# A change to a kernel

A Trainium2 kernel in raw Bass. Each change is traced through the code before it is run; then its result is given, and at the end why.

## The inputs

The reference program's inputs, by name, type and shape:

~~~text
x: float32 [2048, 256]
adj: float32 [2048, 2048]
L0_gnn_W_sa: float32 [256, 256]
L0_gnn_a_sa: float32 [1, 512]
L0_gnn_W_gcnb: float32 [256, 256]
L0_gnn_b_gcnb: float32 [256]
L0_gnn_Wa: float32 [1, 512]
L0_gnn_ba: float32 [1]
L0_gnn_Wb: float32 [1, 512]
L0_gnn_bb: float32 [1]
L0_ffn_ln1_g: float32 [256]
L0_ffn_ln1_b: float32 [256]
L0_ffn_ln2_g: float32 [256]
L0_ffn_ln2_b: float32 [256]
L0_ffn_wq: float32 [256, 256]
L0_ffn_bq: float32 [256]
L0_ffn_wk: float32 [256, 256]
L0_ffn_bk: float32 [256]
L0_ffn_wv: float32 [256, 256]
L0_ffn_bv: float32 [256]
L0_ffn_wo: float32 [256, 256]
L0_ffn_bo: float32 [256]
L0_ffn_router_w: float32 [256, 8]
L0_ffn_router_b: float32 [8]
L0_ffn_w1: float32 [8, 256, 1024]
L0_ffn_b1: float32 [8, 1024]
L0_ffn_w2: float32 [8, 1024, 256]
L0_ffn_b2: float32 [8, 256]
~~~

## The kernel

This version passes the check below. Parts that the changes do not touch are left out, as marked.

~~~python
from contextlib import ExitStack
import concourse.bass as bass
from concourse import mybir
ALU = mybir.AluOpType
ACT = mybir.ActivationFunctionType
AX = mybir.AxisListType
F32 = mybir.dt.float32
F16 = mybir.dt.float16
U32 = mybir.dt.uint32
P = 128
N, D = 2048, 256
T, KT = N // P, D // P
HEADS, DK = 8, 32
FF, EXPERTS, TOPK = 1024, 8, 2
FT = FF // P
CAP = -(-N * 16 // (10 * EXPERTS))
SLOTS = EXPERTS * CAP
SKIP = 2 * 4096
EPS = 1e-5
LEAK = 0.01
SCALE = 1.0 / float(DK) ** 0.5
QC = 512
PAIR = 2
BANK = 512
HROWS = 3 * DK
def gnn_moe_kernel(nc: bass.Bass, x, adj, W_sa, a_sa, W_gcnb, b_gcnb, Wa, ba, Wb, bb,
                   ln1_g, ln1_b, ln2_g, ln2_b, wq, bq, wk, bk, wv, bv, wo, bo,
                   router_w, router_b, w1, b1, w2, b2, out):
    with ExitStack() as ctx:
        def sb(name, shape, dt=F32):
            return ctx.enter_context(nc.sbuf_tensor(name, shape, dt))
        def sem(name):
            return ctx.enter_context(nc.semaphore(name))
        moe_in = nc.dram_tensor("moe_in", (SLOTS + 1, D), F32, kind="Internal").ap()
        moe_out = nc.dram_tensor("moe_out", (SLOTS + 1, D), F32, kind="Internal").ap()
        X = sb("X", [P, T, D])
        Z = sb("Z", [P, T, D])
        T3 = sb("T3", [P, KT * N])
        R1 = sb("R1", [P, 16384])
        R2 = sb("R2", [P, 12736])
        xT = T3[:, :].rearrange("p (k n) -> p k n", k=KT)
        adj_rows = R1[:, :].rearrange("p (b i n) -> p b i n", b=4, i=PAIR)
        stacks = R1[:, :].bitcast(F16).rearrange("p (s h n) -> p s h n", s=2, h=HEADS)
        q_stack, k_stack = stacks[:, 0], stacks[:, 1]
        NB = R1[:, 0:T * D].rearrange("p (t d) -> p t d", t=T)
        w1_sb = [R1[:, s * 4096:s * 4096 + 2048].rearrange("p (k f) -> p k f", k=KT) for s in range(4)]
        w2_sb = [R1[:, s * 4096 + 2048:(s + 1) * 4096].rearrange("p (f d) -> p f d", f=FT) for s in range(4)]
        HW = D + 1
        GW = D + 2
        H = R2[:, 0:T * HW].rearrange("p (t d) -> p t d", t=T)
        o = T * HW
        G = R2[:, o:o + T * GW].bitcast(F16).rearrange("p (s t d) -> p s t d", s=2, t=T)
        o += T * GW
        neg_sl = R2[:, o:o + N]
        neg_leak_sl = R2[:, o + N:o + 2 * N]
        assert o + 2 * N <= 12736
        V = R2[:, 0:T * D].rearrange("p (t d) -> p t d", t=T)
        PTK = 4
        PT = R2[:, 4096:4096 + PTK * 4 * QC].rearrange("p (s n) -> p s n", s=PTK)
        parts = R2[:, 4096:8192].bitcast(F16).rearrange("p (b s n) -> p b s n", b=2, s=2)
        H2 = R2[:, 0:T * D].rearrange("p (t d) -> p t d", t=T)
        hid = [R2[:, 4096 + b * FT * CAP:4096 + (b + 1) * FT * CAP].rearrange("p (f n) -> p f n", f=FT) for b in range(2)]
        o = 4096 + 2 * FT * CAP
        yrow = [R2[:, o + b * 1024:o + (b + 1) * 1024].rearrange("p (t d) -> p t d", t=4) for b in range(2)]
        assert o + 2048 <= 12736
        YG = R2[:, 4096:8192].rearrange("p (t d) -> p t d", t=T)
        xrow = [T3[:, b * 1024:(b + 1) * 1024].rearrange("p (t d) -> p t d", t=4) for b in range(2)]
        xeT = [T3[:, 2048 + b * KT * CAP:2048 + (b + 1) * KT * CAP].rearrange("p (k n) -> p k n", k=KT) for b in range(2)]
        WA, WB = D + 2, D + 4
        WG = sb("WG", [P, KT, WA + WB])
        wqkvo = sb("wqkvo", [P, 4, KT, D])
        rw = sb("rw", [P, KT, EXPERTS])
        rows = sb("rows", [P, 5, D])
        rb_bc = sb("rb_bc", [P, EXPERTS])
        gate_b = sb("gate_b", [P, 2])
        cols = sb("cols", [P, 4, KT])
        b1c = sb("b1c", [P, EXPERTS, FT])
        b2c = sb("b2c", [P, EXPERTS, KT])
        identf = sb("identf", [P, P])
# ... lines 80 to 103 left out
        yT = scratch[:, 2048:2048 + KT * CAP].rearrange("p (k n) -> p k n", k=KT)
# ... lines 105 to 109 left out
        def piece(at, words):
            return small[:, at * P:at * P + words]
# ... lines 112 to 128 left out
        wide = [ctx.enter_context(nc.psum_tensor(f"wide{i}", [P, 2 * BANK], F32)) for i in range(2)]
        B = [wide[i // 2][:, i % 2 * BANK:(i % 2 + 1) * BANK] for i in range(4)]
        B += [ctx.enter_context(nc.psum_tensor(f"B{i}", [P, BANK], F32))[:, :] for i in range(4, 8)]
        x_in = [sem(f"x_in{i}") for i in range(4)]
        adj_in = [sem(f"adj_in{i}") for i in range(4)]
        gnn_w_in, block_w_in, bias_in, experts_b_in = sem("gnn_w_in"), sem("block_w_in"), sem("bias_in"), sem("experts_b_in")
# ... lines 135 to 173 left out
        s_mm = sem("s_mm")
# ... lines 175 to 180 left out
        wo_done = sem("wo_done")
        x2_made = sem("x2_made")
        lg_done = sem("lg_done")
        sel_made = sem("sel_made")
        pos_done = sem("pos_done")
        slots_made = sem("slots_made")
        scattered = sem("scattered")
        w_in = [sem(f"w_in{i}") for i in range(4)]
        xe_in = [sem(f"xe_in{i}") for i in range(2)]
        xe_turned = sem("xe_turned")
        xe_kept = sem("xe_kept")
        f1_done = sem("f1_done")
        f1_kept = sem("f1_kept")
        f2_done = sem("f2_done")
        f2_kept = sem("f2_kept")
        y_turned = sem("y_turned")
        y_kept = sem("y_kept")
        y_out = [sem(f"y_out{i}") for i in range(2)]
        gathered = sem("gathered")
        summed = sem("summed")
        stored = sem("stored")
        xv = x.rearrange("(t p) d -> p t d", p=P)
        outv = out.rearrange("(t p) d -> p t d", p=P)
        CH = T // PAIR
        JP = T // 2
        UNITS = (HEADS // 4) * (N // QC)
        POOL_KT = (0, 1, 3, 4, 6, 7, 9, 10, 12, 13)
        PE_KT = (2, 5, 8, 11, 14, 15)
        POOL_OPS = len(POOL_KT) - 1
        STEPS = 4 * T
        PAIRS = 32
        RING = [("scores", i) for i in range(PAIRS)]
        for h in range(4):
            RING.insert(min(8 * (h + 1) + 2 + h, PAIRS + h), ("row", h))
        RING_STEPS = (1, 1, 5, 7, 8, 9, 13, 13, 16, 18, 19, 21, 21, 24, 26, 27, 28, 30, 32, 34, 35, 35, 37, 38,
                      40, 41, 44, 46, 47, 49, 49, 53, 53, 57, 57, 62)
        assert len(RING_STEPS) == len(RING)
        def ring_at(n):
            return [k for k in range(len(RING)) if RING_STEPS[k] == n]
        def ring_readers(u, k):
            if k < 2:
                u, k = u - 1, k + len(RING)
            if u < 0:
                return None
            kind, i = RING[k - 2]
            return (kind, PAIRS * u + i + 1) if kind == "scores" else (kind, 4 * u + i + 1)
        full = CAP // P
        rest = CAP - full * P
        tile_rows = [P] * full + [rest]
        def column(v):
            return v.rearrange("(k p) -> p k", p=P)
        block = ctx.enter_context(nc.Block())
        @block.sync
        def _(sp):
            with nc.allow_non_contiguous_dma(reason="small vectors"):
# ... lines 236 to 248 left out
                for c in range(CH):
# ... lines 250 to 259 left out
                    if c == 3:
# ... lines 261 to 263 left out
                        for e in range(EXPERTS):
                            sp.dma_start(b1c[:, e, :], column(b1[e])).then_inc(experts_b_in, 16)
                            sp.dma_start(b2c[:, e, :], column(b2[e])).then_inc(experts_b_in, 16)
                sp.wait_ge(const_made, 7)
                full_rows = (SLOTS + 1) // P * P
                sp.dma_start(moe_in[0:full_rows].rearrange("(t p) d -> p t d", p=P),
                             zeros[:, :].unsqueeze(1).to_broadcast((P, full_rows // P, D))).then_inc(moe_zeroed, 16)
                sp.dma_start(moe_in[full_rows:SLOTS + 1], zeros[0:SLOTS + 1 - full_rows, :]).then_inc(moe_zeroed, 16)
                sp.dma_start(moe_out[0:1], zeros[0:1, :]).then_inc(moe_zeroed, 16)
                for n in range(4):
                    s, g = n // 2, n % 2
                    sp.wait_ge(qk_hi, 4 * (n + 1))
                    sp.wait_ge(qk_lo, 4 * (n + 1))
                    for j in range(4):
                        for r, part in enumerate(((0, 0, 1), (0, 1, 0))[s]):
                            sp.dma_start(stacks[r * DK:(r + 1) * DK, s, 4 * g + j, :],
                                         parts[j * DK:(j + 1) * DK, n % 2, part, :]).then_inc(stacked[n % 2], 16)
                sp.wait_ge(s_mm, UNITS * STEPS)
                for e in range(4):
                    sp.dma_start(w1_sb[e], w1[e].rearrange("(k p) f -> p k f", p=P)).then_inc(w_in[e], 16)
                    sp.dma_start(w2_sb[e], w2[e].rearrange("(f p) d -> p f d", p=P)).then_inc(w_in[e], 16)
                sp.wait_ge(scattered, 16 * T)
                sp.wait_ge(lg_done, 1)
                def load_xe(e):
                    if e >= 2:
                        sp.wait_ge(xe_turned, 2 * (e - 1))
                    r = 1 + e * CAP
                    sp.dma_start(xrow[e % 2][:, 0:full, :],
                                 moe_in[r:r + full * P].rearrange("(t p) d -> p t d", p=P)).then_inc(xe_in[e % 2], 16)
                    sp.dma_start(xrow[e % 2][0:rest, full, :], moe_in[r + full * P:r + CAP]).then_inc(xe_in[e % 2], 16)
                load_xe(0)
                for e in range(EXPERTS):
                    if e + 1 < EXPERTS:
                        load_xe(e + 1)
                    sp.wait_ge(y_kept, 4 * (e + 1))
                    r = 1 + e * CAP
                    sp.dma_start(moe_out[r:r + full * P].rearrange("(t p) d -> p t d", p=P),
                                 yrow[e % 2][:, 0:full, :]).then_inc(y_out[e % 2], 16)
                    sp.dma_start(moe_out[r + full * P:r + CAP], yrow[e % 2][0:rest, full, :]).then_inc(y_out[e % 2], 16)
                    if e + 4 < EXPERTS:
                        sp.wait_ge(f2_done, KT * (e + 1))
                        sp.dma_start(w1_sb[e % 4], w1[e + 4].rearrange("(k p) f -> p k f", p=P)).then_inc(w_in[e % 4], 16)
                        sp.dma_start(w2_sb[e % 4], w2[e + 4].rearrange("(f p) d -> p f d", p=P)).then_inc(w_in[e % 4], 16)
                for i in range(4):
                    sp.wait_ge(summed, 4 * (i + 1))
                    sp.dma_start(outv[:, 4 * i:4 * i + 4, :], X[:, 4 * i:4 * i + 4, :]).then_inc(stored, 16)
                sp.wait_ge(stored, 64)
        @block.gpsimd
        def _(pool):
            nc.gpsimd.memset(identf[:, :], 0.0).then_inc(pool_step, 1)
            nc.gpsimd.memset(tri16[:, :], 1.0).then_inc(pool_step, 1)
            nc.gpsimd.memset(zeros[:, :], 0.0).then_inc(const_made, 1)
            nc.gpsimd.memset(ones16[:, :], 1.0).then_inc(const_made, 1)
            nc.gpsimd.memset(onesf[:, :], 1.0).then_inc(const_made, 1)
            nc.gpsimd.memset(half[:, :], -0.5).then_inc(const_made, 1)
            nc.gpsimd.iota(eid[:, :], [[1, EXPERTS]], base=0, channel_multiplier=0,
                           allow_small_or_imprecise_dtypes=True).then_inc(const_made, 1)
            nc.gpsimd.iota(eoff[:, :], [[CAP, EXPERTS]], base=0, channel_multiplier=0,
                           allow_small_or_imprecise_dtypes=True).then_inc(const_made, 1)
            pool.wait_ge(pool_step, 2)
            nc.gpsimd.affine_select(out=identf[:, :], in_=identf[:, :], compare_op=ALU.not_equal, fill=1.0,
                                    base=0, pattern=[[-1, P]], channel_multiplier=1).then_inc(pool_step, 1)
            nc.gpsimd.affine_select(out=tri16[:, :], in_=tri16[:, :], compare_op=ALU.is_ge, fill=0.0,
                                    base=0, pattern=[[1, P]], channel_multiplier=-1).then_inc(const_made, 1)
            pool.wait_ge(pool_step, 3)
            nc.gpsimd.tensor_copy(ident16[:, :], identf[:, :]).then_inc(const_made, 1)
            pool.wait_ge(const_made, 8)
            def inv_std(n):
                pool.wait_ge(var_made, n + 1)
                nc.gpsimd.tensor_tensor(rstd[:, :], veps[:, :], half[:, :], ALU.pow).then_inc(rstd_made, 1)
            for n in range(3):
                inv_std(n)
            for u in range(UNITS):
                for i in range(1, len(POOL_KT)):
                    kt = POOL_KT[i]
                    first = i == 1
                    if first and u > 0:
                        pool.wait_ge(den_done, u)
                    else:
                        pool.wait_ge(pool_summed, u * POOL_OPS + i - 1)
                    pool.wait_ge(p_made, STEPS * u + 4 * kt + 4)
                    nc.gpsimd.tensor_tensor(pool_sum, PT[:, POOL_KT[0] % PTK, :] if first else pool_sum,
                                            PT[:, kt % PTK, :], ALU.add).then_inc(pool_summed, 1)
            inv_std(3)
            pool.wait_ge(slots_made, 1)
            pool.wait_ge(moe_zeroed, 48)
            for t in range(T):
                pool.indirect_dma_start(moe_in[:, :], bass.IndirectOffsetOnAxis(ap=slot_s[:, t:t + 1], axis=0),
                                        H2[:, t, :], None, bounds_check=SLOTS, oob_is_err=False).then_inc(scattered, 16)
            for b in range(2):
                pool.wait_ge(y_out[b], 16 * EXPERTS)
            pool.wait_ge(f2_done, KT * EXPERTS)
            for t in range(T):
                pool.indirect_dma_start(YG[:, t, :], None, moe_out[:, :],
                                        bass.IndirectOffsetOnAxis(ap=slot_g[:, t:t + 1], axis=0),
                                        bounds_check=SLOTS, oob_is_err=False).then_inc(gathered, 16)
        @block.tensor
        def _(pe):
            mm = nc.tensor.matmul
            pe.wait_ge(const_made, 8)
            turn_n = [0]
            def turn_rows(src, ready0):
                for c in range(4):
                    pe.wait_ge(rows_ready, ready0 + 4 * (c + 1))
                    for k in range(KT):
                        i = turn_n[0]
                        if i >= 2:
                            pe.wait_ge(turned_kept, i - 1)
                        for j in range(4):
                            ins = nc.tensor.transpose(B[i % 2][:, j * P:(j + 1) * P],
                                                      src[:, 4 * c + j, k * P:(k + 1) * P], identf[:, :])
                        ins.then_inc(turned, 1)
                        turn_n[0] += 1
# ... lines 377 to 395 left out
            def turn_adj(c, jp):
                n = c * JP + jp
                if jp == 0:
                    pe.wait_ge(adj_in[c % 4], 16 * (c // 4 + 1))
                if n >= 4:
                    pe.wait_ge(adjT_kept, n - 3)
                    pe.wait_ge(e_masked, n - 3)
                for j in range(2):
                    for i in range(PAIR):
                        ins = nc.tensor.transpose(B[n % 4][:, (j * PAIR + i) * P:(j * PAIR + i + 1) * P],
                                                  adj_rows[:, c % 4, i, (2 * jp + j) * P:(2 * jp + j + 1) * P], identf[:, :])
                ins.then_inc(adjT_done, 1)
# ... lines 408 to 452 left out
            NC = N // QC
# ... lines 454 to 473 left out
            def scores(u, n):
                g, c = u // NC, u % NC
                kt, h = n // 4, n % 4
                m = STEPS * u + n
                if m >= 2:
                    pe.wait_ge(p_made, m - 1)
                mm(B[4 + m % 2], k_stack[0:HROWS + 1, 4 * g + h, kt * P:(kt + 1) * P],
                   q_stack[0:HROWS + 1, 4 * g + h, c * QC:(c + 1) * QC], start=True, stop=True).then_inc(s_mm, 1)
            def sum_rows(src, first, last):
                for h in range(4):
                    ins = mm(B[7][h * DK:(h + 1) * DK, :], onesf[:, :], src[:, h * QC:(h + 1) * QC], start=first, stop=last)
                return ins
            def weigh(u, kt):
                g = u // NC
                pe.wait_ge(p_made, STEPS * u + 4 * kt + 4)
                if kt == 0 and u > 0:
                    pe.wait_ge(ctx_saved, u)
# ... lines 491 to 498 left out
            def sum_p(u):
                pe.wait_ge(pool_summed, (u + 1) * POOL_OPS)
                sum_rows(pool_sum, False, True).then_inc(den_done, 1)
            pe.wait_ge(stacked[0], 16 * 24)
            pe.wait_ge(stacked[1], 16 * 24)
# ... lines 504 to 522 left out
            sum_p(UNITS - 1)
            pe.wait_ge(ctx_kept, UNITS)
            for t in range(T):
                if t >= 2:
# ... lines 527 to 534 left out
            for t in range(T):
                for k in range(KT):
                    ins = mm(B[2][:, t * EXPERTS:(t + 1) * EXPERTS], xT[:, k, t * P:(t + 1) * P], rw[:, k, :],
                             start=(k == 0), stop=(k == KT - 1))
            ins.then_inc(lg_done, 1)
            pe.wait_ge(sel_made, 1)
            mm(B[3][:, 0:T * EXPERTS], tri16[:, :], sel16[:, :, :].rearrange("p t e -> p (t e)"), start=True, stop=False)
            mm(B[3][:, 0:T * EXPERTS], ones16[:, :], pre16[:, :, :].rearrange("p t e -> p (t e)"),
               start=False, stop=True).then_inc(pos_done, 1)
            for e in range(EXPERTS):
                pe.wait_ge(xe_in[e % 2], 32 * (e // 2 + 1))
                for k in range(KT):
                    if e > 0:
                        pe.wait_ge(xe_kept, 2 * (e - 1) + k + 1)
                    for i, r in enumerate(tile_rows):
                        ins = nc.tensor.transpose(B[k][:, i * P:i * P + r], xrow[e % 2][0:r, i, k * P:(k + 1) * P],
                                                  identf[0:r, 0:r])
                    ins.then_inc(xe_turned, 1)
                pe.wait_ge(w_in[e % 4], 32 * (e // 4 + 1))
                pe.wait_ge(xe_kept, 2 * (e + 1))
                for f in range(FT):
                    m = e * FT + f
                    if m >= 2:
                        pe.wait_ge(f1_kept, m - 1)
                    for k in range(KT):
                        ins = mm(B[2 + m % 2][:, 0:CAP], w1_sb[e % 4][:, k, f * P:(f + 1) * P], xeT[e % 2][:, k, :],
                                 start=(k == 0), stop=(k == KT - 1))
                    ins.then_inc(f1_done, 1)
                for d in range(KT):
                    if e > 0:
                        pe.wait_ge(f2_kept, 2 * (e - 1) + d + 1)
                    for f in range(FT):
                        pe.wait_ge(f1_kept, e * FT + f + 1)
                        ins = mm(B[4 + d][:, 0:CAP], w2_sb[e % 4][:, f, d * P:(d + 1) * P], hid[e % 2][:, f, :],
                                 start=(f == 0), stop=(f == FT - 1))
                    ins.then_inc(f2_done, 1)
                pe.wait_ge(f2_kept, 2 * (e + 1))
                for i, r in enumerate(tile_rows):
                    m = 4 * e + i
                    if m >= 2:
                        pe.wait_ge(y_kept, m - 1)
                    for d in range(KT):
                        ins = nc.tensor.transpose(B[6 + m % 2][0:r, d * P:(d + 1) * P], yT[:, d, i * P:i * P + r], identf[:, :])
                    ins.then_inc(y_turned, 1)
        @block.scalar
        def _(act):
            act_n = [0]
            def link(ins):
                act_n[0] += 1
                ins.then_inc(act_step, 1)
                act.wait_ge(act_step, act_n[0])
            A = nc.scalar.activation
            def keep_turned(n0, scale_bias):
                for i in range(8):
                    c, k = i // KT, i % KT
                    act.wait_ge(turned, n0 + i + 1)
                    dst = xT[:, k, c * BANK:(c + 1) * BANK]
                    if scale_bias:
                        A(dst, B[(n0 + i) % 2][:, :], ACT.Identity, bias=cols[:, 1, k:k + 1], scale=cols[:, 0, k:k + 1]).then_inc(turned_kept, 1)
                    else:
                        A(dst, B[(n0 + i) % 2][:, :], ACT.Copy).then_inc(turned_kept, 1)
            keep_turned(0, False)
            for t in range(T):
                act.wait_ge(proj_done, t + 1)
                A(G[:, 0, t, :], B[4 + t % 2][:, 0:GW], ACT.Copy).then_inc(proj_act, 1)
            for c in range(4):
                act.wait_ge(sl_done, c + 1)
                A(neg_sl[:, c * BANK:(c + 1) * BANK], B[6 + c % 2][:, :], ACT.Copy, scale=-1.0).then_inc(act_step, 1)
                A(neg_leak_sl[:, c * BANK:(c + 1) * BANK], B[6 + c % 2][:, :], ACT.Copy, scale=-LEAK).then_inc(sl_kept, 1)
                act_n[0] += 1
            def gates(c):
                act.wait_ge(gate_v, c + 1)
                A(gt[:, :, 2:4], gt[:, :, 0:2], ACT.Exp, scale=-1.0).then_inc(gate_e, 1)
                act.wait_ge(gnn_v, c + 1)
                A(gv[:, :, 2, :], gv[:, :, 1, :], ACT.Exp, scale=-1.0).then_inc(gnn_e, 1)
            for c in range(CH):
                for jp in range(JP):
                    n = c * JP + jp
                    act.wait_ge(logit_made, 2 * (n + 1))
                    if n >= 2:
                        act.wait_ge(e_masked, n - 1)
                    A(ex[:, n % 2, :], tb[:, n % 2, :], ACT.Exp).then_inc(e_made, 1)
                    act.wait_ge(adjT_done, n + 1)
                    if n >= 3:
                        act.wait_ge(gnn_mm, n - 2)
                    A(Ab[:, n % 3, :], B[n % 4][:, :], ACT.Copy).then_inc(adjT_kept, 1)
                    if jp == 1 and c > 0:
                        gates(c - 1)
            gates(CH - 1)
            act.wait_ge(bias_in, 160)
            keep_turned(8, True)
            for n in range(4):
                for c in range(4):
                    act.wait_ge(qk_done, 4 * n + c + 1)
                    if n >= 2:
                        act.wait_ge(stacked[n % 2], 16 * 12)
                    A(parts[:, n % 2, 0, c * QC:(c + 1) * QC], B[2 + c % 2][:, :], ACT.Identity,
                      bias=cols[:, 2 + n // 2, n % 2:n % 2 + 1]).then_inc(qk_hi, 1)
            act.wait_ge(stacked[0], 16 * 24)
            act.wait_ge(stacked[1], 16 * 24)
            def place_max(u, h):
                g, c = u // NC, u % NC
                act.wait_ge(max_turned, 4 * u + h + 1)
                A(q_stack[HROWS:HROWS + 1, 4 * g + h, c * QC:(c + 1) * QC],
                  wide[RING.index(("row", h)) % 2][0:1, 0:QC], ACT.Copy).then_inc(max_placed, 1)
            NC = N // QC
            for h in range(4):
# ... lines 642 to 646 left out
            for m in range(UNITS * STEPS):
                u, kt, h = m // STEPS, m % STEPS // 4, m % 4
                if u + 1 < UNITS and m % STEPS in row_steps:
                    place_max(u + 1, row_steps[m % STEPS])
                act.wait_ge(s_mm, m + 1)
                if h == 0 and m >= 4 * PTK:
                    k0 = m // 4 - PTK
                    u0, kt0 = k0 // T, k0 % T
                    act.wait_ge(pv_done, k0 + 1)
                    if kt0 in POOL_KT:
                        act.wait_ge(pool_summed, u0 * POOL_OPS + max(POOL_KT.index(kt0), 1))
                A(PT[:, kt % PTK, h * QC:(h + 1) * QC], B[4 + m % 2], ACT.Exp, scale=SCALE).then_inc(p_made, 1)
            keep_turned(16, False)
            act.wait_ge(experts_b_in, 32 * EXPERTS)
            for e in range(EXPERTS):
                for f in range(FT):
                    m = e * FT + f
                    act.wait_ge(f1_done, m + 1)
                    if e >= 2:
                        act.wait_ge(f2_done, KT * (e - 1))
                    A(hid[e % 2][:, f, :], B[2 + m % 2][:, 0:CAP], ACT.Gelu, bias=b1c[:, e, f:f + 1]).then_inc(f1_kept, 1)
        @block.vector
        def _(dve):
            v = nc.vector
            n_step = [0]
            def step(ins):
                n_step[0] += 1
                ins.then_inc(dve_step, 1)
            def settle():
                dve.wait_ge(dve_step, n_step[0])
            def link(ins):
                step(ins)
                settle()
            norms = [0]
            def norm_stats(src, wait=None):
                for t in range(T):
                    if wait is not None:
                        wait(t)
                    step(v.bn_stats(stats[:, t, :], src[:, t, :]))
                settle()
                for t in range(T):
                    step(v.bn_aggr(mv[:, t, :], stats[:, t, :]))
                settle()
                v.tensor_scalar(veps[:, :], mv[:, :, 1], EPS, None, ALU.add).then_inc(var_made, 1)
                norms[0] += 1
                dve.wait_ge(rstd_made, norms[0])
            def normalise(dst, src, t):
                return v.tensor_scalar(dst[:, t, :], src[:, t, :], mv[:, t, 0:1], rstd[:, t:t + 1], ALU.subtract, ALU.mult)
# ... lines 695 to 709 left out
            for t in range(T):
# ... lines 711 to 714 left out
                step(v.tensor_tensor(u2[:, t, :], B[4 + t % 2][:, GW:GW + 2], gate_b[:, :], ALU.add))
                v.tensor_tensor(G[:, 1, t, :], B[4 + t % 2][:, 0:GW], G[:, 0, t, :], ALU.subtract).then_inc(proj_dve, 1)
            settle()
            step(v.tensor_scalar(neg_sr[:, 0, :], sc[:, :, 1], -1.0, None, ALU.mult))
# ... lines 719 to 739 left out
            def mask(n):
                dve.wait_ge(e_made, n + 1)
                dve.wait_ge(adjT_kept, n + 1)
                if n >= 3:
                    dve.wait_ge(gnn_mm, n - 2)
                v.tensor_tensor(Eb[:, n % 3, :], B[n % 4][:, :], ex[:, n % 2, :], ALU.mult).then_inc(e_masked, 1)
            def gate(c):
                t0 = c * PAIR
# ... lines 748 to 768 left out
            def add_gnn(c):
                t0 = c * PAIR
                dve.wait_ge(gnn_e, c + 1)
                link(v.tensor_scalar(gv[:, :, 2, :], gv[:, :, 2, :], 1.0, None, ALU.add))
                link(v.reciprocal(gv[:, :, 0, :], gv[:, :, 2, :]))
                step(v.tensor_tensor(X[:, t0:t0 + PAIR, :], X[:, t0:t0 + PAIR, :], gv[:, :, 0, :], ALU.add))
# ... lines 775 to 794 left out
            for n in range(4):
                for c in range(4):
                    dve.wait_ge(qk_hi, 4 * n + c + 1)
                    v.scalar_tensor_tensor(out=parts[:, n % 2, 1, c * QC:(c + 1) * QC], in0=B[2 + c % 2][:, :],
                                           scalar=cols[:, 2 + n // 2, n % 2:n % 2 + 1],
                                           in1=parts[:, n % 2, 0, c * QC:(c + 1) * QC],
                                           op0=ALU.add, op1=ALU.subtract).then_inc(qk_lo, 1)
            v.memset(k_stack[HROWS:HROWS + 1, :, :], 1.0).then_inc(ones_row, 1)
            for t in range(T):
                dve.wait_ge(v_done, t + 1)
                v.tensor_tensor(V[:, t, :], B[4 + t % 2][:, 0:D], rows[:, 1, :], ALU.add).then_inc(v_kept, 1)
            NC = N // QC
            def read_max(u, k):
# ... lines 808 to 814 left out
                if i % 8 == 7:
# ... lines 816 to 819 left out
                    if u > 0:
                        dve.wait_ge(max_turned, 4 * (u - 1) + h + 1)
                    v.tensor_scalar(nm16[:, hs], nm[:, hs], -1.0, None, ALU.mult).then_inc(negmax, 1)
            def save_ctx(u):
                g, c = u // NC, u % NC
                dve.wait_ge(pv_done, T * (u + 1))
                v.tensor_copy(xT[:, g, c * QC:(c + 1) * QC], B[6]).then_inc(ctx_saved, 1)
            def divide_ctx(u):
                g, c = u // NC, u % NC
                dve.wait_ge(den_done, u + 1)
                link(v.reciprocal(rden, B[7]))
                dve.wait_ge(ctx_saved, u + 1)
                part = xT[:, g, c * QC:(c + 1) * QC]
                v.tensor_tensor(part, part, rden, ALU.mult).then_inc(ctx_kept, 1)
            for k in range(len(RING)):
                read_max(0, k)
# ... lines 836 to 849 left out
            for t in range(T):
                dve.wait_ge(wo_done, t + 1)
                v.tensor_tensor(Z[:, t, :], B[t % 2][:, 0:D], Z[:, t, :], ALU.add).then_inc(x2_made, 1)
            dve.wait_ge(x2_made, T)
            norm_stats(Z)
# ... lines 855 to 860 left out
            for t in range(T):
                v.tensor_tensor(H2[:, t, :], H2[:, t, :], rows[:, 4, :], ALU.add).then_inc(rows_ready, 1)
            for t in range(T):
                step(v.tensor_tensor(X[:, t, :], X[:, t, :], Z[:, t, :], ALU.add))
            dve.wait_ge(lg_done, 1)
            for t in range(T):
                step(v.tensor_tensor(lg[:, t, :], B[2][:, t * EXPERTS:(t + 1) * EXPERTS], rb_bc[:, :], ALU.add))
# ... lines 868 to 896 left out
            settle()
            link(v.tensor_tensor(val[:, :, :], val[:, :, :], kept[:, :, :], ALU.mult))
            link(v.tensor_reduce(slot[:, :], val[:, :, :], AX.X, ALU.max))
            link(v.tensor_scalar(slot_off[:, :], slot[:, :], 0.0, float(SKIP), ALU.is_equal, ALU.mult))
            link(v.tensor_tensor(slot_sc[:, :], slot[:, :], slot_off[:, :], ALU.add))
            step(v.tensor_copy(slot_g[:, :], slot[:, :]))
            settle()
            v.tensor_copy(slot_s[:, :], slot_sc[:, :]).then_inc(slots_made, 1)
            def keep_xe(e):
                for k in range(KT):
                    dve.wait_ge(xe_turned, 2 * e + k + 1)
                    v.tensor_copy(xeT[e % 2][:, k, :], B[k][:, 0:CAP]).then_inc(xe_kept, 1)
            dve.wait_ge(experts_b_in, 32 * EXPERTS)
            for e in range(EXPERTS):
                keep_xe(e)
                for d in range(KT):
                    dve.wait_ge(f2_done, KT * e + d + 1)
                    if e > 0:
                        dve.wait_ge(y_turned, 4 * e)
                    v.tensor_scalar(yT[:, d, :], B[4 + d][:, 0:CAP], b2c[:, e, d:d + 1], None, ALU.add).then_inc(f2_kept, 1)
                for i, r in enumerate(tile_rows):
                    dve.wait_ge(y_turned, 4 * e + i + 1)
                    if e >= 2:
                        dve.wait_ge(y_out[e % 2], 32 * (e // 2))
                    v.tensor_copy(yrow[e % 2][0:r, i, :], B[6 + (4 * e + i) % 2][0:r, 0:D]).then_inc(y_kept, 1)
            dve.wait_ge(gathered, 16 * T)
            settle()
            for t in range(T):
                v.tensor_tensor(X[:, t, :], X[:, t, :], YG[:, t, :], ALU.add).then_inc(summed, 1)
_INS = ['x', 'adj', 'L0_gnn_W_sa', 'L0_gnn_a_sa', 'L0_gnn_W_gcnb', 'L0_gnn_b_gcnb', 'L0_gnn_Wa', 'L0_gnn_ba',
        'L0_gnn_Wb', 'L0_gnn_bb', 'L0_ffn_ln1_g', 'L0_ffn_ln1_b', 'L0_ffn_ln2_g', 'L0_ffn_ln2_b', 'L0_ffn_wq',
        'L0_ffn_bq', 'L0_ffn_wk', 'L0_ffn_bk', 'L0_ffn_wv', 'L0_ffn_bv', 'L0_ffn_wo', 'L0_ffn_bo',
        'L0_ffn_router_w', 'L0_ffn_router_b', 'L0_ffn_w1', 'L0_ffn_b1', 'L0_ffn_w2', 'L0_ffn_b2']
def kernel(**inputs):
    import numpy as _np
# ... lines 932 to 936 left out
    for name in _INS:
        a = _np.ascontiguousarray(inputs[name])
        arrays[f"in_{name}_dram"] = a
        args.append(nc.dram_tensor(f"in_{name}_dram", a.shape, _mybir.dt.from_np(a.dtype), kind="ExternalInput").ap())
    args.append(nc.dram_tensor("out_dram", (N, D), _mybir.dt.from_np(_np.dtype("float32")), kind="ExternalOutput").ap())
# ... lines 942 to 945 left out
~~~

## The check

Each version is built for the chip and then run in the instruction-level simulator with its race detector on. The run must end, and the outputs must be finite and agree with the reference within bounds. A version can fail by a data race, a semaphore race, a deadlock, NaN or inf, wrong values, a read of memory that it has not written, or a refusal by the build. The simulator fills memory that was never written with NaN and refuses most reads of bytes that still belong to an earlier tile.

## Change 1, to the kernel above

~~~diff
--- before.py
+++ after.py
@@ -15,6 +15,7 @@
 FT = FF // P
 CAP = -(-N * 16 // (10 * EXPERTS))
 SLOTS = EXPERTS * CAP
+WSCALE = 64.0
 SKIP = 2 * 4096
 EPS = 1e-5
 LEAK = 0.01
@@ -43,8 +44,10 @@
         stacks = R1[:, :].bitcast(F16).rearrange("p (s h n) -> p s h n", s=2, h=HEADS)
         q_stack, k_stack = stacks[:, 0], stacks[:, 1]
         NB = R1[:, 0:T * D].rearrange("p (t d) -> p t d", t=T)
-        w1_sb = [R1[:, s * 4096:s * 4096 + 2048].rearrange("p (k f) -> p k f", k=KT) for s in range(4)]
-        w2_sb = [R1[:, s * 4096 + 2048:(s + 1) * 4096].rearrange("p (f d) -> p f d", f=FT) for s in range(4)]
+        w_land = [R1[:, 8192 + b * 4096:8192 + (b + 1) * 4096] for b in range(2)]
+        w_split = [R1[:, o:o + 4096].bitcast(F16).rearrange("p (s n) -> p s n", s=2) for o in (4096, 0)]
+        w1_of = [w[:, :, 0:2048].rearrange("p s (k f) -> p s k f", k=KT) for w in w_split]
+        w2_of = [w[:, :, 2048:4096].rearrange("p s (f d) -> p s f d", f=FT) for w in w_split]
         HW = D + 1
         GW = D + 2
         H = R2[:, 0:T * HW].rearrange("p (t d) -> p t d", t=T)
@@ -58,14 +61,17 @@
         PTK = 4
         PT = R2[:, 4096:4096 + PTK * 4 * QC].rearrange("p (s n) -> p s n", s=PTK)
         parts = R2[:, 4096:8192].bitcast(F16).rearrange("p (b s n) -> p b s n", b=2, s=2)
-        H2 = R2[:, 0:T * D].rearrange("p (t d) -> p t d", t=T)
-        hid = [R2[:, 4096 + b * FT * CAP:4096 + (b + 1) * FT * CAP].rearrange("p (f n) -> p f n", f=FT) for b in range(2)]
-        o = 4096 + 2 * FT * CAP
+        H2 = R1[:, 0:T * D].rearrange("p (t d) -> p t d", t=T)
+        HIDN = FT * CAP
+        hid = [R2[:, b * HIDN:(b + 1) * HIDN].bitcast(F16).rearrange("p (s f n) -> p s f n", s=2, f=FT) for b in range(2)]
+        hid32 = [R2[:, 2 * HIDN + b * CAP:2 * HIDN + (b + 1) * CAP] for b in range(2)]
+        o = 2 * HIDN + 2 * CAP
         yrow = [R2[:, o + b * 1024:o + (b + 1) * 1024].rearrange("p (t d) -> p t d", t=4) for b in range(2)]
         assert o + 2048 <= 12736
-        YG = R2[:, 4096:8192].rearrange("p (t d) -> p t d", t=T)
+        YG = R1[:, 8192:12288].rearrange("p (t d) -> p t d", t=T)
         xrow = [T3[:, b * 1024:(b + 1) * 1024].rearrange("p (t d) -> p t d", t=4) for b in range(2)]
-        xeT = [T3[:, 2048 + b * KT * CAP:2048 + (b + 1) * KT * CAP].rearrange("p (k n) -> p k n", k=KT) for b in range(2)]
+        xeT = [T3[:, 2048 + b * KT * CAP:2048 + (b + 1) * KT * CAP].bitcast(F16).rearrange(
+            "p (s k n) -> p s k n", s=2, k=KT) for b in range(2)]
         WA, WB = D + 2, D + 4
         WG = sb("WG", [P, KT, WA + WB])
         wqkvo = sb("wqkvo", [P, 4, KT, D])
@@ -184,11 +190,16 @@
         sel_made = sem("sel_made")
         pos_done = sem("pos_done")
         slots_made = sem("slots_made")
-        scattered = sem("scattered")
-        w_in = [sem(f"w_in{i}") for i in range(4)]
+        scattered = [sem(f"scattered{i}") for i in range(4)]
+        w_in = [sem(f"w_in{i}") for i in range(2)]
+        w_hi = sem("w_hi")
+        w_lo = sem("w_lo")
+        hid_hi = sem("hid_hi")
+        hid_lo = sem("hid_lo")
+        xe_hi = sem("xe_hi")
         xe_in = [sem(f"xe_in{i}") for i in range(2)]
         xe_turned = sem("xe_turned")
-        xe_kept = sem("xe_kept")
+        xe_lo = sem("xe_lo")
         f1_done = sem("f1_done")
         f1_kept = sem("f1_kept")
         f2_done = sem("f2_done")
@@ -196,7 +207,7 @@
         y_turned = sem("y_turned")
         y_kept = sem("y_kept")
         y_out = [sem(f"y_out{i}") for i in range(2)]
-        gathered = sem("gathered")
+        gathered = [sem(f"gathered{i}") for i in range(4)]
         summed = sem("summed")
         stored = sem("stored")
         xv = x.rearrange("(t p) d -> p t d", p=P)
@@ -278,32 +289,41 @@
                         for r, part in enumerate(((0, 0, 1), (0, 1, 0))[s]):
                             sp.dma_start(stacks[r * DK:(r + 1) * DK, s, 4 * g + j, :],
                                          parts[j * DK:(j + 1) * DK, n % 2, part, :]).then_inc(stacked[n % 2], 16)
-                sp.wait_ge(s_mm, UNITS * STEPS)
-                for e in range(4):
-                    sp.dma_start(w1_sb[e], w1[e].rearrange("(k p) f -> p k f", p=P)).then_inc(w_in[e], 16)
-                    sp.dma_start(w2_sb[e], w2[e].rearrange("(f p) d -> p f d", p=P)).then_inc(w_in[e], 16)
-                sp.wait_ge(scattered, 16 * T)
-                sp.wait_ge(lg_done, 1)
+                def load_w(e):
+                    sp.dma_start(w_land[e % 2][:, 0:2048].rearrange("p (k f) -> p k f", k=KT),
+                                 w1[e].rearrange("(k p) f -> p k f", p=P)).then_inc(w_in[e % 2], 16)
+                    sp.dma_start(w_land[e % 2][:, 2048:4096].rearrange("p (f d) -> p f d", f=FT),
+                                 w2[e].rearrange("(f p) d -> p f d", p=P)).then_inc(w_in[e % 2], 16)
                 def load_xe(e):
-                    if e >= 2:
-                        sp.wait_ge(xe_turned, 2 * (e - 1))
                     r = 1 + e * CAP
                     sp.dma_start(xrow[e % 2][:, 0:full, :],
                                  moe_in[r:r + full * P].rearrange("(t p) d -> p t d", p=P)).then_inc(xe_in[e % 2], 16)
                     sp.dma_start(xrow[e % 2][0:rest, full, :], moe_in[r + full * P:r + CAP]).then_inc(xe_in[e % 2], 16)
-                load_xe(0)
-                for e in range(EXPERTS):
-                    if e + 1 < EXPERTS:
-                        load_xe(e + 1)
+                def store_y(e):
                     sp.wait_ge(y_kept, 4 * (e + 1))
                     r = 1 + e * CAP
                     sp.dma_start(moe_out[r:r + full * P].rearrange("(t p) d -> p t d", p=P),
                                  yrow[e % 2][:, 0:full, :]).then_inc(y_out[e % 2], 16)
                     sp.dma_start(moe_out[r + full * P:r + CAP], yrow[e % 2][0:rest, full, :]).then_inc(y_out[e % 2], 16)
-                    if e + 4 < EXPERTS:
-                        sp.wait_ge(f2_done, KT * (e + 1))
-                        sp.dma_start(w1_sb[e % 4], w1[e + 4].rearrange("(k p) f -> p k f", p=P)).then_inc(w_in[e % 4], 16)
-                        sp.dma_start(w2_sb[e % 4], w2[e + 4].rearrange("(f p) d -> p f d", p=P)).then_inc(w_in[e % 4], 16)
+                sp.wait_ge(s_mm, UNITS // 2 * STEPS)
+                load_w(0)
+                sp.wait_ge(s_mm, UNITS * STEPS)
+                load_w(1)
+                for i in range(4):
+                    sp.wait_ge(scattered[i], 16 * 4)
+                sp.wait_ge(lg_done, 1)
+                load_xe(0)
+                load_xe(1)
+                for e in range(EXPERTS):
+                    if e + 2 < EXPERTS:
+                        sp.wait_ge(w_hi, 4 * (e + 1))
+                        sp.wait_ge(w_lo, 4 * (e + 1))
+                        load_w(e + 2)
+                        sp.wait_ge(xe_turned, 2 * (e + 1))
+                        load_xe(e + 2)
+                    if e > 0:
+                        store_y(e - 1)
+                store_y(EXPERTS - 1)
                 for i in range(4):
                     sp.wait_ge(summed, 4 * (i + 1))
                     sp.dma_start(outv[:, 4 * i:4 * i + 4, :], X[:, 4 * i:4 * i + 4, :]).then_inc(stored, 16)
@@ -349,14 +369,15 @@
             pool.wait_ge(moe_zeroed, 48)
             for t in range(T):
                 pool.indirect_dma_start(moe_in[:, :], bass.IndirectOffsetOnAxis(ap=slot_s[:, t:t + 1], axis=0),
-                                        H2[:, t, :], None, bounds_check=SLOTS, oob_is_err=False).then_inc(scattered, 16)
+                                        H2[:, t, :], None, bounds_check=SLOTS, oob_is_err=False).then_inc(scattered[t // 4], 16)
             for b in range(2):
                 pool.wait_ge(y_out[b], 16 * EXPERTS)
-            pool.wait_ge(f2_done, KT * EXPERTS)
+            pool.wait_ge(w_hi, 4 * EXPERTS)
+            pool.wait_ge(w_lo, 4 * EXPERTS)
             for t in range(T):
                 pool.indirect_dma_start(YG[:, t, :], None, moe_out[:, :],
                                         bass.IndirectOffsetOnAxis(ap=slot_g[:, t:t + 1], axis=0),
-                                        bounds_check=SLOTS, oob_is_err=False).then_inc(gathered, 16)
+                                        bounds_check=SLOTS, oob_is_err=False).then_inc(gathered[t // 4], 16)
         @block.tensor
         def _(pe):
             mm = nc.tensor.matmul
@@ -541,41 +562,55 @@
             mm(B[3][:, 0:T * EXPERTS], tri16[:, :], sel16[:, :, :].rearrange("p t e -> p (t e)"), start=True, stop=False)
             mm(B[3][:, 0:T * EXPERTS], ones16[:, :], pre16[:, :, :].rearrange("p t e -> p (t e)"),
                start=False, stop=True).then_inc(pos_done, 1)
-            for e in range(EXPERTS):
+            PARTS = ((0, 0), (0, 1), (1, 0))
+            def turn_xe(e):
                 pe.wait_ge(xe_in[e % 2], 32 * (e // 2 + 1))
                 for k in range(KT):
                     if e > 0:
-                        pe.wait_ge(xe_kept, 2 * (e - 1) + k + 1)
+                        pe.wait_ge(xe_lo, 2 * (e - 1) + k + 1)
                     for i, r in enumerate(tile_rows):
                         ins = nc.tensor.transpose(B[k][:, i * P:i * P + r], xrow[e % 2][0:r, i, k * P:(k + 1) * P],
                                                   identf[0:r, 0:r])
                     ins.then_inc(xe_turned, 1)
-                pe.wait_ge(w_in[e % 4], 32 * (e // 4 + 1))
-                pe.wait_ge(xe_kept, 2 * (e + 1))
+            def turn_y(e, i):
+                pe.wait_ge(f2_kept, 2 * (e + 1))
+                m, r = 4 * e + i, tile_rows[i]
+                if m >= 2:
+                    pe.wait_ge(y_kept, m - 1)
+                for d in range(KT):
+                    ins = nc.tensor.transpose(B[6 + m % 2][0:r, d * P:(d + 1) * P], yT[:, d, i * P:i * P + r], identf[:, :])
+                ins.then_inc(y_turned, 1)
+            turn_xe(0)
+            for e in range(EXPERTS):
+                pe.wait_ge(w_hi, 4 * (e + 1))
+                pe.wait_ge(w_lo, 4 * (e + 1))
+                pe.wait_ge(xe_hi, 2 * (e + 1))
+                pe.wait_ge(xe_lo, 2 * (e + 1))
                 for f in range(FT):
                     m = e * FT + f
                     if m >= 2:
                         pe.wait_ge(f1_kept, m - 1)
-                    for k in range(KT):
-                        ins = mm(B[2 + m % 2][:, 0:CAP], w1_sb[e % 4][:, k, f * P:(f + 1) * P], xeT[e % 2][:, k, :],
-                                 start=(k == 0), stop=(k == KT - 1))
+                    for n, (a, b) in enumerate(PARTS):
+                        for k in range(KT):
+                            ins = mm(B[2 + m % 2][:, 0:CAP], w1_of[e % 2][:, a, k, f * P:(f + 1) * P], xeT[e % 2][:, b, k, :],
+                                     start=(n == 0 and k == 0), stop=(n == 2 and k == KT - 1))
                     ins.then_inc(f1_done, 1)
+                    if 1 <= f <= 4 and e > 0:
+                        turn_y(e - 1, f - 1)
+                if e + 1 < EXPERTS:
+                    turn_xe(e + 1)
                 for d in range(KT):
                     if e > 0:
                         pe.wait_ge(f2_kept, 2 * (e - 1) + d + 1)
                     for f in range(FT):
-                        pe.wait_ge(f1_kept, e * FT + f + 1)
-                        ins = mm(B[4 + d][:, 0:CAP], w2_sb[e % 4][:, f, d * P:(d + 1) * P], hid[e % 2][:, f, :],
-                                 start=(f == 0), stop=(f == FT - 1))
+                        pe.wait_ge(hid_hi, e * FT + f + 1)
+                        pe.wait_ge(hid_lo, e * FT + f + 1)
+                        for n, (a, b) in enumerate(PARTS):
+                            ins = mm(B[4 + d][:, 0:CAP], w2_of[e % 2][:, a, f, d * P:(d + 1) * P], hid[e % 2][:, b, f, :],
+                                     start=(f == 0 and n == 0), stop=(f == FT - 1 and n == 2))
                     ins.then_inc(f2_done, 1)
-                pe.wait_ge(f2_kept, 2 * (e + 1))
-                for i, r in enumerate(tile_rows):
-                    m = 4 * e + i
-                    if m >= 2:
-                        pe.wait_ge(y_kept, m - 1)
-                    for d in range(KT):
-                        ins = nc.tensor.transpose(B[6 + m % 2][0:r, d * P:(d + 1) * P], yT[:, d, i * P:i * P + r], identf[:, :])
-                    ins.then_inc(y_turned, 1)
+            for i in range(4):
+                turn_y(EXPERTS - 1, i)
         @block.scalar
         def _(act):
             act_n = [0]
@@ -657,14 +692,36 @@
                         act.wait_ge(pool_summed, u0 * POOL_OPS + max(POOL_KT.index(kt0), 1))
                 A(PT[:, kt % PTK, h * QC:(h + 1) * QC], B[4 + m % 2], ACT.Exp, scale=SCALE).then_inc(p_made, 1)
             keep_turned(16, False)
+            def weight_hi(e, q):
+                part = slice(q * 1024, (q + 1) * 1024)
+                if q == 0:
+                    act.wait_ge(w_in[e % 2], 32 * (e // 2 + 1))
+                    if e >= 2:
+                        act.wait_ge(f2_done, KT * (e - 1))
+                A(w_split[e % 2][:, 0, part], w_land[e % 2][:, part], ACT.Copy, scale=WSCALE).then_inc(w_hi, 1)
+            def x_hi(e):
+                for k in range(KT):
+                    act.wait_ge(xe_turned, 2 * e + k + 1)
+                    A(xeT[e % 2][:, 0, k, :], B[k][:, 0:CAP], ACT.Copy).then_inc(xe_hi, 1)
             act.wait_ge(experts_b_in, 32 * EXPERTS)
+            act.wait_ge(lg_done, 1)
+            for q in range(4):
+                weight_hi(0, q)
+            x_hi(0)
             for e in range(EXPERTS):
                 for f in range(FT):
                     m = e * FT + f
                     act.wait_ge(f1_done, m + 1)
-                    if e >= 2:
-                        act.wait_ge(f2_done, KT * (e - 1))
-                    A(hid[e % 2][:, f, :], B[2 + m % 2][:, 0:CAP], ACT.Gelu, bias=b1c[:, e, f:f + 1]).then_inc(f1_kept, 1)
+                    if m >= 2:
+                        act.wait_ge(hid_lo, m - 1)
+                    A(hid32[m % 2], B[2 + m % 2][:, 0:CAP], ACT.Gelu, bias=b1c[:, e, f:f + 1],
+                      scale=1.0 / WSCALE).then_inc(f1_kept, 1)
+                    if f % 2 == 1 and e + 1 < EXPERTS:
+                        weight_hi(e + 1, f // 2)
+                    act.wait_ge(f1_kept, m + 1)
+                    A(hid[e % 2][:, 0, f, :], hid32[m % 2], ACT.Copy).then_inc(hid_hi, 1)
+                if e + 1 < EXPERTS:
+                    x_hi(e + 1)
         @block.vector
         def _(dve):
             v = nc.vector
@@ -902,26 +959,49 @@
             step(v.tensor_copy(slot_g[:, :], slot[:, :]))
             settle()
             v.tensor_copy(slot_s[:, :], slot_sc[:, :]).then_inc(slots_made, 1)
-            def keep_xe(e):
+            def weight_lo(e, q):
+                part = slice(q * 1024, (q + 1) * 1024)
+                dve.wait_ge(w_hi, 4 * e + q + 1)
+                v.scalar_tensor_tensor(out=w_split[e % 2][:, 1, part], in0=w_land[e % 2][:, part], scalar=WSCALE,
+                                       in1=w_split[e % 2][:, 0, part], op0=ALU.mult, op1=ALU.subtract).then_inc(w_lo, 1)
+            def x_lo(e):
                 for k in range(KT):
-                    dve.wait_ge(xe_turned, 2 * e + k + 1)
-                    v.tensor_copy(xeT[e % 2][:, k, :], B[k][:, 0:CAP]).then_inc(xe_kept, 1)
-            dve.wait_ge(experts_b_in, 32 * EXPERTS)
+                    dve.wait_ge(xe_hi, 2 * e + k + 1)
+                    v.tensor_tensor(xeT[e % 2][:, 1, k, :], B[k][:, 0:CAP], xeT[e % 2][:, 0, k, :],
+                                    ALU.subtract).then_inc(xe_lo, 1)
+            def keep_y(e, i):
+                r = tile_rows[i]
+                dve.wait_ge(y_turned, 4 * e + i + 1)
+                if i == 0 and e >= 2:
+                    dve.wait_ge(y_out[e % 2], 32 * (e // 2))
+                v.tensor_copy(yrow[e % 2][0:r, i, :], B[6 + (4 * e + i) % 2][0:r, 0:D]).then_inc(y_kept, 1)
+            for q in range(4):
+                weight_lo(0, q)
+            x_lo(0)
             for e in range(EXPERTS):
-                keep_xe(e)
+                for f in range(FT):
+                    m = e * FT + f
+                    dve.wait_ge(hid_hi, m + 1)
+                    v.tensor_tensor(hid[e % 2][:, 1, f, :], hid32[m % 2], hid[e % 2][:, 0, f, :],
+                                    ALU.subtract).then_inc(hid_lo, 1)
+                    if f % 2 == 1 and e + 1 < EXPERTS:
+                        weight_lo(e + 1, f // 2)
+                    if 1 <= f <= 4 and e > 0:
+                        keep_y(e - 1, f - 1)
+                if e + 1 < EXPERTS:
+                    x_lo(e + 1)
                 for d in range(KT):
                     dve.wait_ge(f2_done, KT * e + d + 1)
                     if e > 0:
                         dve.wait_ge(y_turned, 4 * e)
-                    v.tensor_scalar(yT[:, d, :], B[4 + d][:, 0:CAP], b2c[:, e, d:d + 1], None, ALU.add).then_inc(f2_kept, 1)
-                for i, r in enumerate(tile_rows):
-                    dve.wait_ge(y_turned, 4 * e + i + 1)
-                    if e >= 2:
-                        dve.wait_ge(y_out[e % 2], 32 * (e // 2))
-                    v.tensor_copy(yrow[e % 2][0:r, i, :], B[6 + (4 * e + i) % 2][0:r, 0:D]).then_inc(y_kept, 1)
-            dve.wait_ge(gathered, 16 * T)
-            settle()
-            for t in range(T):
+                    v.tensor_scalar(yT[:, d, :], B[4 + d][:, 0:CAP], 1.0 / WSCALE, b2c[:, e, d:d + 1],
+                                    ALU.mult, ALU.add).then_inc(f2_kept, 1)
+            for i in range(4):
+                keep_y(EXPERTS - 1, i)
+            settle()
+            for t in range(T):
+                if t % 4 == 0:
+                    dve.wait_ge(gathered[t // 4], 16 * 4)
                 v.tensor_tensor(X[:, t, :], X[:, t, :], YG[:, t, :], ALU.add).then_inc(summed, 1)
 _INS = ['x', 'adj', 'L0_gnn_W_sa', 'L0_gnn_a_sa', 'L0_gnn_W_gcnb', 'L0_gnn_b_gcnb', 'L0_gnn_Wa', 'L0_gnn_ba',
         'L0_gnn_Wb', 'L0_gnn_bb', 'L0_ffn_ln1_g', 'L0_ffn_ln1_b', 'L0_ffn_ln2_g', 'L0_ffn_ln2_b', 'L0_ffn_wq',
~~~

### Trace

1. The diff, hunk by hunk.
 - `WSCALE = 64.0` is added.
 - R1 views: `w_land[0]` is words 8192:12288, `w_land[1]` 12288:16384; `w_split[0]` is 4096:8192, `w_split[1]` 0:4096, both fp16 hi and lo.
 - R2 and T3 views: `H2` moves to R1 0:4096, `YG` to R1 8192:12288, `hid` becomes an fp16 pair, `hid32` is new, `yrow` moves, `xeT` becomes an fp16 pair.
 - Semaphores: `scattered` and `gathered` split in four; `w_in` has two; `w_hi`, `w_lo`, `hid_hi`, `hid_lo`, `xe_hi`, `xe_lo` are new.
 - SP: `load_w`, `load_xe`, `store_y`, first weight load at half of the attention.
 - Pool: split increments, final waits on `w_hi` and `w_lo`.
 - PE: three-part products, `turn_y(e-1)` inside the f loop, `turn_xe(e+1)` before the second product.
 - ACT: `weight_hi`, `x_hi`, Gelu into `hid32`, then a Copy.
 - DVE: the three lo parts, `keep_y`, scaled `yT`, grouped `gathered` waits.

2. Shapes. CAP = ceil(32768/80) = 410. HIDN = 3280 words = 6560 fp16 = 2·8·410. `hid` ends at 6560, `hid32` at 7380, `yrow` at 9428, under 12736. `xeT` pairs hold 820 words = 1640 fp16 = 2·2·410 and end at 3688 of 4096. `w_split` holds 8192 fp16 = 2·4096. The `o` in the `w_split` comprehension is local to it. All fp16 starts are even because 410 is even.

3. Does `load_w(0)` at `s_mm >= UNITS // 2 * STEPS` hit live keys? UNITS = 8, STEPS = 64, so the wait is 256. `k_stack` is the second half of R1: head h occupies 8192+1024h onward. Heads 0..3 are 8192:12288, exactly `w_land[0]`. Units 0..3 have `g = u // NC = 0` and read heads 0..3; units 4..7 read heads 4..7. The max scores (body left out) are for the next unit: `place_max(u + 1, ...)` comes within unit u, so those for unit 3 precede the scores of unit 3. The Trainium skill says matmuls start and complete in program order, so s_mm = 256 covers the earlier reads. `place_max` writes only `q_stack`, 0:8192. `load_w(1)` waits for 512 and takes heads 4..7. Both are closed by their waits.

4. `H2` at R1 0:4096 lies on queries of heads 0..3. Its printed writes follow `dve.wait_ge(x2_made, T)`, reached through `wo_done`, which PE issues after every score. The queries are dead.
 Next overwriter: `weight_hi(1, 0)` at e=0, f=1, into `w_split[1]`. ACT has waited `f1_done` 2; PE waited `xe_hi` 2, behind `xe_turned`, behind `xe_in[0]`, behind SP's four waits `scattered[i]` at 64. Sixteen scatters give four per semaphore, 64 each. The PE transposes of `H2` precede `lg_done`. No reader of `H2` remains.

5. `weight_hi(0, q)` writes the hi half of R1 4096:8192 after `act.wait_ge(lg_done, 1)`; attention is finished, and H2 is not in that range. It reads `w_land[0]` after `w_in[0]` 32, both DMAs in full.

6. Weight ring. For e=2, `weight_hi(2, 0)` runs in trip e=1, f=1 and waits `w_in[0]` 64 and `f2_done` 2, so both products of expert 0 are done with `w_split[0]`. The lo part waits `w_hi` 4e+q+1, 9 for q=0, and inherits that order. SP reloads a landing buffer after `w_hi` and `w_lo` both reach 4(e+1): 4 before `load_w(2)`, 24 before `load_w(7)`. The `w_in[e % 2]` wait of the old round precedes `w_hi`, so no increment of the next round can meet it. PE needs 4(e+1) of both; the four quarters come at f=1,3,5,7 of the previous trip. Last: e=7 needs 32, produced in trip 6.

7. Hidden ring. ACT writes `hid32[m%2]` after `hid_lo` m-1, so the subtraction of m-2 has read it, and that subtraction waited for the Copy of m-2. The Copy itself has `act.wait_ge(f1_kept, m + 1)` before it, which orders the same-engine write and read. Did removing `f2_done, KT * (e - 1)` before the hidden write uncover `hid[e%2]`? At m=16, `f1_done` 17 comes from PE after the second product of expert 1, hence of expert 0; `weight_hi(2,0)` also waited `f2_done` 2 earlier. At m=56, `weight_hi(7,0)` had waited `f2_done` 12. The buffer is free. DVE writes lo after `hid_hi`.

8. x parts and banks. ACT reads B[k], increments `xe_hi`; DVE reads the same bank only after it; `turn_xe(e+1)` waits `xe_lo` 2e+k+1. So no two engines meet in B0 or B1. `xeT[e%2]` for e=2 is written after trip 1's eight `f1_done`, past expert 0. SP loads xrow for e+2 after `xe_turned` 2(e+1), that is after the reading transposes. The early `load_xe(1)` comes after `lg_done`, when xT in T3 is dead.
 B2 and B3 held logits and positions: PE's first f1 follows `xe_in`, scatter and `slots_made`, so DVE has read them.

9. y path. `turn_y(e-1, i)` waits `f2_kept` 2e. The next `yT` write waits `y_turned` 4e, all four tiles. B6 and B7 wait `y_kept` m-1; e.g. m=4 needs 3, so tile 2 has left B6. `keep_y` waits `y_out` only at i=0: for e=2, 32 on `y_out[0]`, and tiles 1..3 follow it on DVE. One wait covers the buffer, since `store_y(0)` sent both DMAs. B4+d is rewritten after `f2_kept` 2(e-1)+d+1.

10. Could the interleaving lock? Trip e=0: PE f1(0), f1(1), then f1(2) needs `f1_kept` 1; ACT and DVE supply. ACT at f=1 needs `w_in[1]`, already issued. PE `turn_xe(1)` needs `xe_in[1]`, issued before the SP loop. f2 needs `hid_lo` 8, which DVE gives before `x_lo(1)`. ACT's `x_hi(1)` waits `turn_xe(1)`, which PE issues before f2.
 Trip 3: PE f1(24), f1(25), `turn_y(2,0)` needs `f2_kept` 6, made by DVE at the end of trip 2. DVE at f=1 waits `w_hi` 17; ACT at f=1 needs `w_in[0]` 96, from SP trip 2 after `w_hi` 12. SP reached trip 2 after `store_y(0)` in trip 1, needing `y_kept` 4, made in DVE trip 1. `keep_y(2,0)` needs `y_out[0]` 32, from `store_y(0)`.
 Tail: PE turns y of 7 after f2; DVE keeps it; SP, having stored 6 in trip 7, stores 7. `y_out[b]` reaches 4·32 = 128 = 16·8. No cycle appears.

11. Gather. YG covers `w_land[0]`, last loaded for e=6; pool waits `w_hi` and `w_lo` 32, so both readers are done. Each `gathered[t//4]` gets 4·16 = 64, waited at t = 0,4,8,12. DVE's direct wait `experts_b_in` is gone: does it read `b2c` in time? ACT waits that semaphore before `weight_hi(0,0)`, and DVE waits `w_hi`. Transitive order closes it.

12. Values. hi = fp16(64w), lo = 64w − hi. `PARTS` gives hi·hi, hi·lo, lo·hi with w first; the omitted lo·lo is about 2^-22 relative. Start falls on n=0,k=0 (f=0 for the second product), stop on the last. Gelu uses `scale=1.0 / WSCALE` with the bias unscaled, matching the skill's `func(scale * in + bias)`. yT multiplies by 1/64, then adds `b2c`. fp16 lands only in SBUF, PSUM stays fp32, and both matmul operands are fp16. Each DVE instruction has at most one PSUM tensor; an immediate and a [P,1] scalar are both scalar operands. Pool touches no PSUM.

13. Weighing. No fault was found on a certain or possible schedule. The riskiest new access is the DMA into `w_land[0]` while attention still runs, closed by `sp.wait_ge(s_mm, UNITS // 2 * STEPS)` together with `g = u // NC`; the next is `w_split[1]` over `H2`, closed by the `scattered[i]` waits. What remains is the left-out max code and builder rules. The forecast is that the version passes.

Verdict before the run: it passes the check (chance of passing: 87 in 100).

### Result

The version passed the check.

## Why change 1 passed

A near version deadlocked:

~~~text
DeadlockException: Deadlock detected!
simulate(): machine quiescent with 52 timeline(s) still parked — deadlock:
  core 0 I-11046: parked on SemWait { wait: SyncWait { sync_type: semaphore, id: 173, ant_name: Some("hid_hi"), wait_mode: sem_ge_imm, wait_value: Some(12), wait_reg: None }, receive_overhead_ns: 7 }
  core 0 I-202: parked on SemWait { wait: SyncWait { sync_type: semaphore, id: 185, ant_name: Some("y_kept"), wait_mode: sem_ge_imm, wait_value: Some(4), wait_reg: None }, receive_overhead_ns: 0 }
[cut]
~~~

From that version to this one (the hunks that bear on the fault; 2 others are left out):

~~~diff
--- before.py
+++ after.py
@@ -573,13 +573,12 @@
                                                   identf[0:r, 0:r])
                     ins.then_inc(xe_turned, 1)
-            def turn_y(e):
+            def turn_y(e, i):
                 pe.wait_ge(f2_kept, 2 * (e + 1))
-                for i, r in enumerate(tile_rows):
-                    m = 4 * e + i
-                    if m >= 2:
-                        pe.wait_ge(y_kept, m - 1)
-                    for d in range(KT):
-                        ins = nc.tensor.transpose(B[6 + m % 2][0:r, d * P:(d + 1) * P], yT[:, d, i * P:i * P + r], identf[:, :])
-                    ins.then_inc(y_turned, 1)
+                m, r = 4 * e + i, tile_rows[i]
+                if m >= 2:
+                    pe.wait_ge(y_kept, m - 1)
+                for d in range(KT):
+                    ins = nc.tensor.transpose(B[6 + m % 2][0:r, d * P:(d + 1) * P], yT[:, d, i * P:i * P + r], identf[:, :])
+                ins.then_inc(y_turned, 1)
             turn_xe(0)
             for e in range(EXPERTS):
@@ -597,6 +596,6 @@
                                      start=(n == 0 and k == 0), stop=(n == 2 and k == KT - 1))
                     ins.then_inc(f1_done, 1)
-                    if f == 2 and e > 0:
-                        turn_y(e - 1)
+                    if 1 <= f <= 4 and e > 0:
+                        turn_y(e - 1, f - 1)
                 if e + 1 < EXPERTS:
                     turn_xe(e + 1)
@@ -970,10 +970,10 @@
                     v.tensor_tensor(xeT[e % 2][:, 1, k, :], B[k][:, 0:CAP], xeT[e % 2][:, 0, k, :],
                                     ALU.subtract).then_inc(xe_lo, 1)
-            def keep_y(e):
-                for i, r in enumerate(tile_rows):
-                    dve.wait_ge(y_turned, 4 * e + i + 1)
-                    if i == 0 and e >= 2:
-                        dve.wait_ge(y_out[e % 2], 32 * (e // 2))
-                    v.tensor_copy(yrow[e % 2][0:r, i, :], B[6 + (4 * e + i) % 2][0:r, 0:D]).then_inc(y_kept, 1)
+            def keep_y(e, i):
+                r = tile_rows[i]
+                dve.wait_ge(y_turned, 4 * e + i + 1)
+                if i == 0 and e >= 2:
+                    dve.wait_ge(y_out[e % 2], 32 * (e // 2))
+                v.tensor_copy(yrow[e % 2][0:r, i, :], B[6 + (4 * e + i) % 2][0:r, 0:D]).then_inc(y_kept, 1)
             for q in range(4):
                 weight_lo(0, q)
@@ -987,6 +987,6 @@
                     if f % 2 == 1 and e + 1 < EXPERTS:
                         weight_lo(e + 1, f // 2)
-                    if f == 3 and e > 0:
-                        keep_y(e - 1)
+                    if 1 <= f <= 4 and e > 0:
+                        keep_y(e - 1, f - 1)
                 if e + 1 < EXPERTS:
                     x_lo(e + 1)
~~~

The riskiest place is the exchange between PE and DVE over B6 and B7 inside the f loop. PE's tile m waits `pe.wait_ge(y_kept, m - 1)`, so two banks let only two tiles go unread.

In the near version, trip 1 ran `turn_y(e - 1)` whole at f == 2. Tile 2 needed `y_kept` 1, but DVE's `keep_y(e - 1)` stood at f == 3, behind `dve.wait_ge(hid_hi, m + 1)` with m = 11, so 12. That `hid_hi` needs `f1_done` 12, which PE issues only after `turn_y`. The message shows I-11046 parked on `hid_hi` 12 and I-202 on `y_kept` 4, which matches SP's `store_y(0)`. PE's own wait is in the cut part; it is likely `y_kept` 1.

Here both engines use `if 1 <= f <= 4 and e > 0` with tile f - 1. In trip 1, tile 2 is turned at f = 3 and needs `y_kept` 1. DVE gives that at f = 1, behind `hid_hi` 10, whose `f1_done` 10 PE had already issued. Tile 3 at f = 4 needs 2, given at f = 2. At f = 1 of trip 2, m = 4 needs 3, given in trip 1. The rule comes from the code: a wait must not need an increment that sits behind the waiter's own later work.

On a chip. No chip run of this version is shown, and a pass in the simulator leaves that open.

The trace in hindsight. The forecast was right. Step 10 decided it, but only in part: it tested the weight, x and store chains and `f2_kept`, then said "No cycle appears" without setting `y_kept` 1 and 2 against PE's f = 3 and 4 in trip 1. Step 9 gave the bank rule with m = 4 only, and took it for safety of the banks rather than progress. Steps 3 and 4 leaned on left-out lines, for the max scores and for the `turn_rows` call and the normalisation. The pass settles these doubts for the simulator only, and the builder's rules in the build.

To carry over. When a ring of two PSUM banks is drained inside another loop, write down for each tile the trip at which the producer waits and the trip at which the consumer frees it, and check that the consumer's preceding waits need nothing that the producer issues later.
